# A change to a kernel

A Trainium2 kernel in raw Bass. Each change is traced through the code before it is run; then its result is given, and at the end why.

## The inputs

From the reference program:

~~~python
kernel_name = 'mk_gnn_resnorm_d4_gnn_r8_3c7a00'
~~~

The reference program's inputs, by name, type and shape:

~~~text
x: float32 [6250, 128]
src: int32 [100000]
dst: int32 [100000]
edge_attr_8: float32 [100000, 8]
edge_weight: float32 [100000]
L0_gnn_W1: float32 [128, 128]
L0_gnn_b1: float32 [128]
L0_gnn_W2: float32 [128, 128]
L0_gnn_b2: float32 [128]
L0_gnn_W3: float32 [128, 128]
L0_gnn_b3: float32 [128]
L0_gnn_Wl: float32 [128, 128]
L0_gnn_bl: float32 [128]
L1_gnn_W1_self: float32 [128, 128]
L1_gnn_W1_neigh: float32 [128, 128]
L1_gnn_b1: float32 [128]
L1_gnn_W2_self: float32 [128, 128]
L1_gnn_W2_neigh: float32 [128, 128]
L1_gnn_b2: float32 [128]
L2_gnn_enc_w1: float32 [128, 128]
L2_gnn_enc_b1: float32 [128]
L2_gnn_enc_w2: float32 [128, 128]
L2_gnn_enc_b2: float32 [128]
L2_gnn_conv_w: float32 [5, 128, 128]
L2_gnn_gru_wih: float32 [384, 128]
L2_gnn_gru_whh: float32 [384, 128]
L2_gnn_gru_bih: float32 [384]
L2_gnn_gru_bhh: float32 [384]
L2_gnn_dec_w1: float32 [128, 128]
L2_gnn_dec_b1: float32 [128]
L2_gnn_dec_w2: float32 [128, 128]
L2_gnn_dec_b2: float32 [128]
L3_gnn_W: float32 [128, 128]
L3_gnn_b: float32 [128]
~~~

## The kernel

This version passes the check below. Parts that the changes do not touch are left out, as marked.

~~~python
from collections import namedtuple
from contextlib import ExitStack, contextmanager
import concourse.bass as bass
from concourse import mybir
F32, BF16, F16 = mybir.dt.float32, mybir.dt.bfloat16, mybir.dt.float16
I32, U16 = mybir.dt.int32, mybir.dt.uint16
ALU, ACT, AX = mybir.AluOpType, mybir.ActivationFunctionType, mybir.AxisListType.X
ds = bass.ds
P = 128
D = 128
N = 6250
E = 100000
CHUNKS = -(-N // P)
NP = CHUNKS * P
TAIL = N - (CHUNKS - 1) * P
STEPS = 5
EPS = 1e-5
ARENA = 49000
TB = 16
B = P * TB
NB = -(-E // B)
TILES = NB * TB
EDGES = TILES * P
EQ_PAIR = (TB + 1) * P
EQ_FAR = TB * P
EQ_SLOT = EQ_FAR * (TB // 2 + 1)
DUMP = NP * NP
SPARE = P * TB
ZONES = 24
FILL_FROM = 1
HALF_UP = (CHUNKS + 1) // 2
KEY_BIT = 0x20000000
BANK = 512
UC = 4
UNITS = -(-CHUNKS // UC)
PAD = UNITS * UC
BLOCKS = UNITS
SWEEPS = ((0, 4, 0), (4, 3, 4), (7, 3, 0), (10, 3, 4))
SPLIT = len(SWEEPS) - 1
SLOT = 4 * BANK
LAP = 8
LAPS = (CHUNKS - 1) // LAP
USED0 = LAP
LN_SCALE = 1024.0
WEIGHTS = ("W1", "W2", "W3T", "Wl", "W1s", "W1n", "W2s", "W2n", "E1T", "E2T", "D1T", "D2T", "L3W",
           "wihT0", "wihT1", "wihT2", "whhT0", "whhT1", "whhT2", "cT0", "cT1", "cT2", "cT3", "cT4")
ROWS = ("b1", "b2", "bl", "sb1", "sb2", "db2", "b4")
COLS = ("b3", "eb1", "eb2", "bi0", "bi1", "bi2", "bh0", "bh1", "bh2", "db1")
def block_width(b):
    return min(BANK, NP - b * BANK)
def walk(eng, lead, main, after):
    lead(0, 0)
    main(0, 0)
    with eng.Fori(0, (UNITS - 1) // 2) as i:
        for q in (1, 0):
            j = 2 * i + (2 - q)
            lead(j, q)
            after(2 * i + (1 - q), 1 - q)
            main(j, q)
    after(UNITS - 1, 0)
def nothing(j, q):
    pass
class Count:
    def __init__(self, eng, sem):
        self.eng, self.sem, self.n, self.over = eng, sem, 0, None
    def mark(self, ins):
        ins.then_inc(self.sem, 1)
        self.n += 1
    def value(self, back=0):
        n = self.n - back
        return n if self.over is None else self.over[0] * self.over[1] + n
    def wait(self, back=0):
        self.eng.wait_ge(self.sem, self.value(back))
    @contextmanager
    def loop(self, start, end, per):
        base = self.n
        with self.eng.Fori(start, end) as i:
            self.over, self.n = (i, per), base - start * per
            yield i
            assert self.n == base - start * per + per, (self.n, base, per)
        self.over, self.n = None, base + (end - start) * per
Programs = namedtuple("Programs", "sync scalar gpsimd vector tensor")
def carve(arena):
    at = [0]
    def take(parts, shape, dtype):
        size = 1
        for s in shape:
            size *= s
        words = -(-size * (2 if dtype in (BF16, F16, U16) else 4) // 32) * 8
        ap = arena[0:parts, at[0]:at[0] + words]
        at[0] += words
        assert at[0] <= arena.shape[1], at[0]
        if dtype != F32:
            ap = ap.bitcast(dtype)
        ap = ap[:, 0:size]
        if len(shape) > 1:
            names = "abcd"[:len(shape)]
            ap = ap.rearrange(f"p ({' '.join(names)}) -> p {' '.join(names)}",
                              **{n: s for n, s in zip(names, shape)})
        return ap
    return take, at
def build_adjacency(nc, io, sems, persist, take, at, psum, c_added):
    W_adj, C_adj, keys = (io[k] for k in ("W_adj", "C_adj", "keys"))
    idx, cnt, deg, ident, zero, wsum = (persist[k] for k in ("idx", "cnt", "deg", "ident", "zero", "wsum"))
    zones, ready, pool_tick, built, w_added = (persist[k] for k in ("zones", "ready", "pool_tick", "built", "w_added"))
    psS = psum[:, 0:2, :]
    psD = psum[:, 3, :]
    psZ, psN, psR = psum[0:ZONES, 4, 0:P], psum[0:NB, 5, 0:P], psum[0:SPLIT, 6, 0:NB]
    Eq = take(P, [2, EQ_SLOT], BF16)
    end = at[0]
    at[0] -= EQ_SLOT // 2
# ... lines 112 to 114 left out
    row_ends = take(P, [2, TILES], I32)
    row_key, row_tmp = take(P, [TILES], I32), take(P, [TILES], I32)
    dst_f = take(P, [TILES], F32)
    at[0] = end
    key, flip, spare = (take(P, [TILES], I32) for _ in range(3))
    spare0 = take(P, [TB], I32)
    dlo, dhi = take(P, [TILES], BF16), take(P, [TILES], BF16)
    V = take(P, [TILES, 4], BF16)
    ones = take(P, [16], BF16)
# ... lines 124 to 128 left out
    ohl, ohh, ohv = take(P, [2, TB, P], BF16), take(P, [2, TB, CHUNKS], BF16), take(P, [2, TB, 4, CHUNKS], BF16)
    total, more = take(P, [2, TB], F32), take(P, [TB], F32)
    mask = take(P, [TB], I32)
    far, near_ = take(P, [ZONES], F32), take(P, [NB], F32)
    farthest, nearest, order = take(ZONES, [1], F32), take(NB, [1], F32), take(NB, [1], F32)
    limits, needed = take(NB, [SPLIT], F32), take(NB, [SPLIT], F32)
    last_of = take(SPLIT, [1], F32)
    names = "rows_in edges_in ramps ident_set zero_set key_set keys_out far_set far_turned zones_set row_used " \
            "equal_set own_set batch_counted cell_set dve_step merged hot_set dump_zeroed x_pad_set needed_set needed_turned"
    s = {n: sems(n) for n in names.split()}
    row_in = [sems(f"row_in{i}") for i in range(2)]
    w_zeroed = [sems(f"w_zeroed{i}") for i in range(2)]
    c_zeroed = [sems(f"c_zeroed{i}") for i in range(2)]
    loaded = persist["loaded"]
    def row_start(j):
        return j * EQ_PAIR if j < TB // 2 else (TB - 1 - j) * EQ_PAIR + (j + 1) * P
    def block_of(j, i):
        at = row_start(j) + (i - j) * P
        return slice(at, at + P)
    def own_at(i):
        return i if i < TB // 2 else TB // 2 + TB - 1 - i
    def sync(sp):
# ... lines 151 to 153 left out
        halves = ((0, HALF_UP), (HALF_UP, CHUNKS))
        C_rows = C_adj[0:DUMP, :].rearrange("(c p k) o -> p c (k o)", p=P, k=NP)
        z16 = zero.bitcast(F16)
        sp.dma_start(W_adj[DUMP:DUMP + SPARE, :].rearrange("(p c) o -> p (c o)", c=16),
                     zero[:, 0:16]).then_inc(s["dump_zeroed"], 16)
        sp.dma_start(C_adj[DUMP:DUMP + SPARE, :].rearrange("(p c) o -> p (c o)", c=16),
                     z16[:, 0:16]).then_inc(s["dump_zeroed"], 16)
        for z in range(BLOCKS):
            at_, width = z * BANK, block_width(z)
            for table, of, zeroed in ((W_rows, zero, w_zeroed), (C_rows, z16, c_zeroed)):
                for u, (c0, c1) in enumerate(halves):
                    if z:
                        sp.wait_ge(zeroed[u], 16 * z)
                    sp.dma_start(table[:, c0:c1, at_:at_ + width],
                                 of[:, 0:width].unsqueeze(1).to_broadcast([P, c1 - c0, width])) \
                        .then_inc(zeroed[u], 16)
        for u in range(2):
            sp.wait_ge(w_zeroed[u], 16 * BLOCKS)
            sp.wait_ge(c_zeroed[u], 16 * BLOCKS)
        sp.wait_ge(s["batch_counted"], 1)
        x, x_nm = io["x"], persist["x_nm"]
# ... lines 175 to 177 left out
        sp.dma_start(x_nm[0:TAIL, CHUNKS - 1, :], x[(CHUNKS - 1) * P:, :]).then_inc(loaded, 16)
        sp.dma_start(persist["weights"], io["weights"].rearrange("w p f -> p w f")).then_inc(loaded, 16)
        sp.dma_start(persist["rows"], io["rows"].rearrange("r f -> (r f)").unsqueeze(0)
                     .to_broadcast([P, len(ROWS) * D]).rearrange("p (r f) -> p r f", f=D)).then_inc(loaded, 16)
        sp.dma_start(persist["cols"], io["cols"]).then_inc(loaded, 16)
    def scalar(act):
        for to, of in ((row_ends[:, 0, :], io["src"]), (row_ends[:, 1, :], io["dst"])):
            act.dma_start(to, of.rearrange("(p t) -> p t", t=TILES)).then_inc(s["rows_in"], 16)
        for to, of in ((ends[:, 1, :], io["dst_t"]), (ends[:, 0, :], io["src_t"]), (w, io["ew_t"])):
            act.dma_start(to, of).then_inc(s["edges_in"], 16)
        act.wait_ge(s["key_set"], 1)
        act.dma_start(keys.rearrange("(p t) -> p t", t=TILES), row_key).then_inc(s["keys_out"], 16)
        act.wait_ge(s["keys_out"], 16)
        rows = keys.rearrange("(b e) -> b e", e=B)
        for b in range(NB):
            if b >= 2:
                act.wait_ge(s["row_used"], b - 1)
            act.dma_start(krow[:, b % 2, :].bitcast(I32),
                          rows[b:b + 1, :].to_broadcast([P, B])).then_inc(row_in[b % 2], 16)
    def gpsimd(pool):
        for to, step in ((ramp, 0), (pcol, 1)):
            pool.iota(to, [[1, to.shape[1]]], base=0, channel_multiplier=step,
                      allow_small_or_imprecise_dtypes=True).then_inc(s["ramps"], 1)
        pool.iota(spare0, [[1, TB]], base=0, channel_multiplier=TB).then_inc(s["ramps"], 1)
        pool.iota(rest, [[P, TILES]], base=0, channel_multiplier=1,
                  allow_small_or_imprecise_dtypes=True).then_inc(s["ramps"], 1)
        pool.memset(pool_tick, 0.0).then_inc(s["ramps"], 1)
        pool.iota(order, [[0, 1]], base=16 * TB, channel_multiplier=16 * TB,
                  allow_small_or_imprecise_dtypes=True).then_inc(s["ramps"], 1)
        for k, (first, n, _) in enumerate(SWEEPS[:SPLIT]):
            pool.memset(limits[:, k:k + 1], float((first + n) * BANK)).then_inc(s["ramps"], 1)
        pool.wait_ge(s["ramps"], 6 + SPLIT)
        pool.memset(ident, 1.0).then_inc(s["ident_set"], 1)
        pool.wait_ge(s["ident_set"], 1)
        pool.affine_select(out=ident, in_=ident, compare_op=ALU.is_equal, fill=0.0, base=0,
                           pattern=[[-1, P]], channel_multiplier=1).then_inc(s["ident_set"], 1)
        pool.wait_ge(s["dump_zeroed"], 32)
        pool.wait_ge(s["zones_set"], 1)
        for b in range(NB):
            if b <= ZONES:
                zeroed = 16 * BLOCKS if b == ZONES else \
                    pool.value_load(zones[b:b + 1, 0:1], min_val=16, max_val=16 * BLOCKS)
                for u in range(2):
                    pool.wait_ge(w_zeroed[u], zeroed)
                    if b == ZONES:
                        pool.wait_ge(c_zeroed[u], zeroed)
                pool.tensor_tensor(pool_tick[:, b + 1:b + 2], pool_tick[:, 0:1], pool_tick[:, 0:1], ALU.add)
            pool.wait_ge(s["cell_set"], b + 1)
            if b:
                pool.wait_ge(w_added, 16 * TB * b)
            for j in range(TB):
                add_column(pool, W_adj, idx, wsum, b * TB + j).then_inc(w_added, 16)
            if b >= FILL_FROM:
                c = b - FILL_FROM
                if c % TB == 0:
                    k = c // TB
                    zeroed = pool.value_load(zones[k:k + 1, 0:1], min_val=16, max_val=16 * BLOCKS)
                    for u in range(2):
                        pool.wait_ge(c_zeroed[u], zeroed)
                    pool.tensor_tensor(pool_tick[:, ZONES + 2 + k:ZONES + 3 + k], pool_tick[:, 0:1],
                                       pool_tick[:, 0:1], ALU.add)
                    if c:
                        pool.wait_ge(c_added, 16 * c)
                add_column(pool, C_adj, idx, cnt, c).then_inc(c_added, 16)
    def vector(dve):
        step = Count(dve, s["dve_step"])
        def link(ins):
            step.mark(ins)
            step.wait()
        dve.memset(zero, 0.0).then_inc(s["zero_set"], 1)
        dve.memset(persist["x_nm"][:, CHUNKS - 1:, :].rearrange("p a b -> p (a b)"), 0.0).then_inc(s["x_pad_set"], 1)
        def cells(to, of_src, of_dst, high, keep_high=None, keep_low=None):
            link(dve.tensor_scalar(to, of_src, float(CHUNKS), None, ALU.mult))
            link(dve.tensor_scalar(high, of_dst, 7, None, ALU.logical_shift_right))
            if keep_high is not None:
                dve.tensor_copy(keep_high, high)
            link(dve.tensor_tensor(to, to, high, ALU.add))
            link(dve.tensor_scalar(to, to, 7, None, ALU.logical_shift_left))
            link(dve.tensor_scalar(high, of_dst, P - 1, None, ALU.bitwise_and))
            if keep_low is not None:
                dve.tensor_copy(keep_low, high)
            link(dve.tensor_tensor(to, to, high, ALU.bitwise_or))
        dve.wait_ge(s["rows_in"], 32)
        cells(row_key, row_ends[:, 0, :], row_ends[:, 1, :], row_tmp)
        dve.tensor_scalar(row_key, row_key, KEY_BIT, None, ALU.bitwise_or).then_inc(s["key_set"], 1)
        dve.wait_ge(s["edges_in"], 48)
        link(dve.tensor_copy(dst_f, ends[:, 1, :]))
        dve.tensor_reduce(far, dst_f[:, 0:ZONES * TB].rearrange("p (b j) -> p b j", j=TB), AX, ALU.max) \
            .then_inc(s["far_set"], 1)
        dve.tensor_reduce(near_, dst_f.rearrange("p (b j) -> p b j", j=TB), AX, ALU.min) \
            .then_inc(s["far_set"], 1)
        cells(cell, ends[:, 0, :], ends[:, 1, :], tmp, dhi, dlo)
        dve.tensor_scalar(key, cell, KEY_BIT, None, ALU.bitwise_or)
        dve.wait_ge(s["far_turned"], 1)
        link(dve.tensor_reduce(farthest, psZ, AX, ALU.max))
        link(dve.tensor_copy(zones, farthest))
        link(dve.tensor_scalar(zones, zones, 9, None, ALU.logical_shift_right))
        dve.tensor_scalar(zones, zones, 16.0, 16.0, ALU.mult, ALU.add).then_inc(s["zones_set"], 1)
        dve.wait_ge(s["ramps"], 6 + SPLIT)
        dve.tensor_scalar(V[:, :, 3], rest, E - 0.5, None, ALU.is_lt)
        link(dve.tensor_scalar(spare0, spare0, DUMP, None, ALU.bitwise_or))
        link(dve.tensor_copy(spare.bitcast(U16).rearrange("p (b j) -> p b j", j=2 * TB),
                             spare0.bitcast(U16).unsqueeze(1).to_broadcast([P, NB, 2 * TB])))
        dve.tensor_tensor(flip, cell, spare, ALU.bitwise_xor)
        link(dve.tensor_copy(V[:, :, 0], w))
        link(dve.tensor_tensor(rest, w, V[:, :, 0], ALU.subtract))
# ... lines 284 to 287 left out
        dve.tensor_copy(rampb, ramp)
        link(dve.tensor_scalar(upto, ramp, pcol[:, 0:1], None, ALU.is_ge))
        keyf = key.bitcast(F32)
        def compare(b, slot):
            dve.wait_ge(row_in[slot], 16 * (b // 2 + 1))
            if b >= 2:
                dve.wait_ge(s["batch_counted"], b - 1)
            for j in range(TB):
                at = row_start(j)
                ins = dve.tensor_scalar(Eq[:, slot, at:at + (TB - j) * P], krow[:, slot, j * P:],
                                        keyf[:, b * TB + j:b * TB + j + 1], None, ALU.is_equal, ALU.add,
                                        accum_out=total[:, slot, j:j + 1])
            ins.then_inc(s["row_used"], 1)
            dve.tensor_tensor(ohl[:, slot], rampb.unsqueeze(1).to_broadcast([P, TB, P]),
                              dlo[:, b * TB:(b + 1) * TB].unsqueeze(2).to_broadcast([P, TB, P]), ALU.is_equal)
            dve.tensor_tensor(ohh[:, slot], rampb[:, 0:CHUNKS].unsqueeze(1).to_broadcast([P, TB, CHUNKS]),
                              dhi[:, b * TB:(b + 1) * TB].unsqueeze(2).to_broadcast([P, TB, CHUNKS]),
                              ALU.is_equal).then_inc(s["hot_set"], 1)
            dve.wait_ge(s["row_used"], b + 1)
            half = TB // 2
            near = Eq[:, slot, 0:half * EQ_PAIR].rearrange("p (r f) -> p r f", f=EQ_PAIR)[:, :, 0:P]
            far = Eq[:, slot, EQ_FAR:EQ_FAR * (half + 1)].rearrange("p (r f) -> p r f", f=EQ_FAR)[:, :, 0:P]
            for first, own in ((0, near), (half, far)):
                dve.tensor_tensor(Et[:, slot, first:first + half, :], own,
                                  upto.unsqueeze(1).to_broadcast([P, half, P]), ALU.mult)
            dve.wait_ge(s["hot_set"], b + 1)
            dve.tensor_tensor(ohv[:, slot], ohh[:, slot].unsqueeze(2).to_broadcast([P, TB, 4, CHUNKS]),
                              V[:, b * TB:(b + 1) * TB, :].unsqueeze(3).to_broadcast([P, TB, 4, CHUNKS]),
                              ALU.mult).then_inc(s["equal_set"], 1)
        def merge(b, slot):
            dve.wait_ge(s["batch_counted"], b + 1)
            sums = psS[:, slot, 0:TB * 5].rearrange("p (i c) -> p i c", c=5)
            at = slice(b * TB, (b + 1) * TB)
            dve.tensor_reduce(wsum[:, at], sums[:, :, 0:3], AX, ALU.add)
            dve.tensor_copy(cnt[:, at], sums[:, :, 3])
            dve.scalar_tensor_tensor(out=more, in0=sums[:, :, 4], scalar=-1.0, in1=total[:, slot, :], op0=ALU.mult,
                                     op1=ALU.add).then_inc(s["merged"], 1)
            dve.wait_ge(s["merged"], 3 * b + 1)
            dve.tensor_scalar(mask, more, 0.0, -1.0, ALU.is_equal, ALU.mult).then_inc(s["merged"], 1)
            dve.wait_ge(s["merged"], 3 * b + 2)
            dve.tensor_tensor(mask, mask, flip[:, at], ALU.bitwise_and).then_inc(s["merged"], 1)
            dve.wait_ge(s["merged"], 3 * b + 3)
            dve.tensor_tensor(idx[:, at], mask, spare[:, at], ALU.bitwise_xor).then_inc(s["cell_set"], 1)
        compare(0, 0)
        for b in range(NB):
            if b + 1 < NB:
                compare(b + 1, (b + 1) % 2)
            merge(b, b % 2)
            if b == 1:
                dve.wait_ge(s["far_turned"], 2)
                link(dve.tensor_reduce(nearest, psN, AX, ALU.min))
                dve.tensor_scalar(needed, limits, nearest[:, 0:1], order[:, 0:1], ALU.is_gt, ALU.mult) \
                    .then_inc(s["needed_set"], 1)
            if b == 3:
                dve.wait_ge(s["needed_turned"], 1)
                link(dve.tensor_reduce(last_of, psR, AX, ALU.max))
                link(dve.tensor_scalar(last_of, last_of, 16.0 * TB, None, ALU.max))
                dve.tensor_copy(ready, last_of).then_inc(persist["ready_set"], 1)
        parts = psD[:, 0:4 * CHUNKS].rearrange("p (c k) -> p c k", c=4)
        link(dve.tensor_copy(deg[:, 0:4, :], parts))
        link(dve.tensor_tensor(deg[:, 0, :], deg[:, 0, :], deg[:, 1, :], ALU.add))
        link(dve.tensor_tensor(deg[:, 0, :], deg[:, 0, :], deg[:, 2, :], ALU.add))
        dve.wait_ge(s["ramps"], 6 + SPLIT)
        dve.tensor_copy(ones, ones).then_inc(built, 1)
    def tensor(pe):
        pe.wait_ge(s["zero_set"], 1)
        pe.matmul(psD[:, 0:4 * CHUNKS], zero[:, 0:P], zero[:, 0:4 * CHUNKS], start=True, stop=False,
                  skip_group_check=True)
        pe.wait_ge(s["ident_set"], 2)
        pe.wait_ge(s["far_set"], 2)
        pe.transpose(psZ, far, ident).then_inc(s["far_turned"], 1)
        pe.transpose(psN, near_, ident).then_inc(s["far_turned"], 1)
        def batch(b, slot):
            pe.wait_ge(s["equal_set"], b + 1)
            if not isinstance(b, int) or b >= 2:
                pe.wait_ge(s["cell_set"], b - 1)
            for i in range(TB):
                for j in range(i + 1):
                    pe.matmul(psS[:, slot, 5 * i:5 * i + 4], Eq[:, slot, block_of(j, i)],
                              V[:, ds(b * TB + j, 1), :].rearrange("p a c -> p (a c)"),
                              start=(i == 0 and j == 0), stop=False, skip_group_check=True)
                pe.matmul(psS[:, slot, 5 * i + 4:5 * i + 5], Et[:, slot, own_at(i), :], ones[:, 0:1],
                          start=False, stop=(i == TB - 1), skip_group_check=True)
            for j in range(TB):
                ins = pe.matmul(psD[:, 0:4 * CHUNKS], ohl[:, slot, j, :],
                                ohv[:, slot, j].rearrange("p c k -> p (c k)"),
                                start=False, stop=False, skip_group_check=True)
            ins.then_inc(s["batch_counted"], 1)
        batch(0, 0)
        batch(1, 1)
        batch(2, 0)
        pe.wait_ge(s["needed_set"], 1)
        pe.transpose(psR, needed, ident[0:NB, 0:NB]).then_inc(s["needed_turned"], 1)
        with pe.Fori(1, NB // 2) as i:
            for u in range(2):
                batch(2 * i + 1 + u, 1 - u)
    return Programs(sync, scalar, gpsimd, vector, tensor)
def add_column(pool, table, idx, values, t):
    return pool.indirect_dma_start(table, bass.IndirectOffsetOnAxis(idx[:, t:t + 1], 0), values[:, t:t + 1], None,
                                   compute_op=ALU.add)
def stage_list():
    stages = [("start", None, (True, None, True)), ("gcn", 0, (True, None, True)), ("gcn", 1, (True, None, True)),
              ("gcn", 2, (False, "ln", False)),
              ("sage", 0, None), ("split", 0, (False, 0, False)),
              ("sage", 1, None), ("encode", None, None), ("split", 1, (False, 1, False))]
    stages += [("gru", n, (False, 1, False)) for n in range(STEPS - 1)]
    return stages + [("gru", STEPS - 1, None), ("decode", None, (False, "ln", True)), ("last", None, None)]
class Bases:
    def __init__(self):
        self.products = self.read = self.seconds = 1
        self.features = self.inputs = self.gates = self.norms = 0
        self.used, self.sweep, self.selfs, self.sum_dve, self.sum_act = USED0, 0, 0, 0, 0
    def advance(self, name, arg, feeds):
        has = lambda *names: UNITS if name in names else 0
        self.products += has("gcn", "sage", "gru", "decode", "last", "encode")
        self.seconds += has("sage", "split", "decode", "encode") + (UNITS if (name, arg) in
                                                           [("gcn", 2)] + [("gru", n) for n in range(STEPS - 1)] else 0)
        self.features += UNITS if feeds else 0
        self.inputs += has("gcn", "sage", "last", "split")
        self.gates += has("gru")
        self.norms += UNITS if (name, arg) in (("gcn", 2), ("sage", 1)) or name in ("decode", "last") else 0
        self.read += has("gcn", "sage", "gru", "last")
def run_layers(nc, io, sems, persist, take, at, psum, c_added):
    W_adj, C_adj = io["W_adj"], io["C_adj"]
    idx, cnt, deg, ready = (persist[k] for k in ("idx", "cnt", "deg", "ready"))
    built, w_added, ready_set = (persist[k] for k in ("built", "w_added", "ready_set"))
    top = at[0]
    ring32 = take(P, [LAP + 1, SLOT], F32)
    end = at[0]
    at[0] = top
# ... lines 418 to 431 left out
    sum_in = persist["sum_in"]
# ... lines 433 to 445 left out
    ident, ident16 = persist["ident"], take(P, [P], F16)
# ... lines 447 to 452 left out
    up, down = take(P, [2], F32), take(P, [2], F32)
    tick = take(P, [8], F32)
# ... lines 455 to 463 left out
    def unit(ap, j):
        return ap[:, ds(j * BANK, BANK)]
    def nodes(ap, j):
        return ap[:, ds(j * UC, UC), :]
    def bank_nm(b):
        return psum[:, b, :].rearrange("p (c f) -> p c f", f=D)
    def gpsimd(pool):
        for c in range(NB - FILL_FROM, TILES):
            if c % TB == 0:
                pool.wait_ge(c_added, 16 * c)
            add_column(pool, C_adj, idx, cnt, c).then_inc(c_added, 16)
        scales = 0
        for k, (name, arg, feeds) in enumerate(stages):
            if (name, arg) == ("sage", 1) or name == "decode":
                before = units_before(stages, k)
                bias = {"sage": None, "decode": row["b4"]}[name]
                def keep(j, q):
                    pool.wait_ge(s["unit_set"], j + (before + 1))
                    if bias is None:
                        ins = pool.tensor_copy(nodes(x_nm, j), unit_out[:, q])
                    else:
                        ins = pool.tensor_tensor(nodes(x_nm, j), unit_out[:, q],
                                                 bias.unsqueeze(1).to_broadcast([P, UC, D]), ALU.add)
                    ins.then_inc(s["kept"], 1)
                walk(pool, nothing, keep, nothing)
            if name == "split":
                scales += 1
                pool.wait_ge(s["ext_set"], scales)
                pool.partition_all_reduce(peak, extremes, P, bass.bass_isa.ReduceOp.absmax) \
                    .then_inc(s["peak_set"], 1)
    def sync(sp):
        used, wide_before = USED0, True
        sp.wait_ge(built, 1)
        sp.wait_ge(ready_set, 1)
        for k, (_, _, feeds) in enumerate(stages):
            if feeds is None:
# ... lines 500 to 507 left out
            for sweep, (first, n, _) in enumerate(SWEEPS):
                c0 = first * BANK
                width = min(n * BANK, NP - c0)
                def load(c, slot):
                    sp.dma_start(ring[:, slot, 0:width], table[ds(c * P, P), c0:c0 + width]) \
                        .then_inc(landed[slot], 16)
                if used > CHUNKS:
                    sp.wait_ge(s["chunk_used"], used - CHUNKS + 1)
                if added is not None:
                    sp.wait_ge(added, 16 * TILES if sweep == SPLIT else
                               sp.value_load(ready[sweep:sweep + 1, 0:1], min_val=16 * TB, max_val=16 * TILES))
                load(0, LAP)
                with sp.Fori(0, LAPS) as i:
                    for u in range(LAP):
# ... lines 522 to 534 left out
        base = Bases()
# ... lines 536 to 545 left out
            def wait_read(j, behind):
                if isinstance(j, int) and j < behind:
                    return
                if name in ("encode", "decode"):
                    pe.wait_ge(s["new_set"], j + (base_new + 1 - behind))
                else:
                    pe.wait_ge(s["products_read"], j + (base.read + 1 - behind))
# ... lines 553 to 587 left out
                def wait_second(behind):
                    if isinstance(j, int) and j < behind:
                        return
                    pe.wait_ge(s["seconds_read"], j + (base.seconds + 1 - behind))
# ... lines 592 to 642 left out
            def own_features(sweep):
                first, n, bank = SWEEPS[sweep]
                for c in range(first * UC, min((first + n) * UC, CHUNKS)):
                    to = psum[:, bank + c // UC - first, c % UC * P:c % UC * P + P]
                    for part in range(1 if wide else 2):
                        lhs = h_nm[:, c, :] if wide else h_parts[:, part, c * P:(c + 1) * P]
                        ins = pe.matmul(to, lhs, ident if wide else ident16, start=False, stop=False,
                                        skip_group_check=True)
                ins.then_inc(s["selfs_added"], 1)
# ... lines 652 to 663 left out
            def run(i, half, c0):
                for u in range(4):
                    c = c0 + u
                    need = (i * 2 + (half + (u == 3))) + (feat + 1)
                    chunk(c, 4 * half + u, 0, 16 * i + 16 * (laps + 1), False, need)
# ... lines 669 to 710 left out
        base = Bases()
# ... lines 712 to 764 left out
            def root(j):
                act.wait_ge(s["var_set"], j + (base.norms + 1))
                act.activation(std, meanvar[:, :, 1], ACT.Sqrt, bias=eps).then_inc(s["std_set"], 1)
# ... lines 768 to 825 left out
    def vector(dve):
        step = Count(dve, s["dve_step"])
        base = Bases()
        scales = 0
        def link(ins):
            step.mark(ins)
            step.wait()
        def spread(ap):
            return ap.unsqueeze(2).to_broadcast([P, UC, D])
        def along(r):
            return r.unsqueeze(1).to_broadcast([P, UC, D])
# ... lines 837 to 861 left out
        for k, (name, arg, feeds) in enumerate(stages):
# ... lines 863 to 885 left out
            def two_parts(of, j):
                hi, lo = (h_parts[:, p_, :].rearrange("p (c f) -> p c f", f=D)[:, ds(j * UC, UC), :]
                          for p_ in range(2))
                link(dve.tensor_scalar(hi, of, LN_SCALE, None, ALU.mult))
                dve.scalar_tensor_tensor(out=lo, in0=of, scalar=LN_SCALE, in1=hi, op0=ALU.mult,
                                         op1=ALU.subtract).then_inc(s["features_set"], 1)
                dve.wait_ge(s["features_set"], j + (base.features + 1))
            def out_free(j, seconds_of=True, kept_of=True):
                if isinstance(j, int) and j < 2:
                    return
                if seconds_of:
                    dve.wait_ge(s["seconds"], j + (base.seconds - 1))
                if kept_of:
                    dve.wait_ge(s["kept"], j + (kept - 1))
            def main(j, q):
# ... lines 901 to 954 left out
                elif name == "gru":
# ... lines 956 to 968 left out
                    else:
                        link(dve.tensor_tensor(diff, diff, new_n, ALU.add))
                        dve.tensor_scalar(to, diff, 0.0, None, ALU.max).then_inc(s["unit_set"], 1)
                    dve.wait_ge(s["unit_set"], j + (base_units + 1))
            def after(j, q):
                if name == "split" or (name == "gru" and feeds):
# ... lines 975 to 977 left out
                    dve.scalar_tensor_tensor(out=unit(h_parts[:, 1, :], j), in0=psum[:, bank, :],
                                             scalar=up[:, which:which + 1], in1=unit(h_parts[:, 0, :], j),
                                             op0=ALU.mult, op1=ALU.subtract).then_inc(s["seconds_read"], 1)
                    dve.wait_ge(s["seconds_read"], j + (base.seconds + 1))
                    dve.tensor_copy(tick[:, 3:4], tick[:, 1:2]).then_inc(s["features_set"], 1)
                elif name == "decode":
                    norm_at[0] = j + (base.norms + 1)
# ... lines 985 to 994 left out
            if name == "split":
                scales += 1
                link(dve.tensor_reduce(extremes[:, 0:1], h_fm[:, 0:NP], AX, ALU.max))
                dve.tensor_reduce(extremes[:, 1:2], h_fm[:, 0:NP], AX, ALU.min).then_inc(s["ext_set"], 1)
                dve.wait_ge(s["peak_set"], scales)
                link(dve.tensor_reduce(top_abs, peak, AX, ALU.max))
# ... lines 1001 to 1007 left out
                link(dve.tensor_scalar(down[:, arg:arg + 1].bitcast(I32), expo2, 23, None,
                                       ALU.logical_shift_left))
                dve.tensor_copy(tick[:, 4:5], tick[:, 1:2]).then_inc(s["consts_set"], 1)
            per = marks_per_unit(name, arg, feeds)
            start_n = step.n
# ... lines 1013 to 1046 left out
            base.advance(name, arg, feeds)
            dve.tensor_copy(tick[:, 1:2], tick[:, 1:2]).then_inc(s["dve_stage"], 1)
    return Programs(sync, scalar, gpsimd, vector, tensor)
NEXT_GRU = {("split", 1): 0} | {("gru", n): n + 1 for n in range(STEPS - 1)}
def units_before(stages, k):
    return UNITS * sum((n, a) == ("gcn", 2) or n in ("sage", "gru", "decode") for n, a, _ in stages[:k])
def new_before(stages, k):
    return 1 + UNITS * sum(n in ("encode", "gru", "decode") for n, _, _ in stages[:k])
def hi_before(stages, k):
    return UNITS * sum(n in ("split", "decode") or (n == "gru" and f is not None) for n, _, f in stages[:k])
def marks_per_unit(name, arg, feeds):
    if name == "gcn":
        return 3 if arg == 2 else 0
    return {"start": 0, "sage": 3 if arg == 1 else 1, "last": 2, "split": 0, "encode": 0,
            "gru": 3 if feeds else 4, "decode": 5}[name]
def gnn_kernel(nc, io):
    with ExitStack() as ctx:
        arena = ctx.enter_context(nc.sbuf_tensor("arena", [P, ARENA], F32))
        psum = ctx.enter_context(nc.psum_tensor("psum", [P, 8, BANK], F32))
        def sems(name):
            return ctx.enter_context(nc.semaphore(name))
        take, at = carve(arena)
        persist = dict(idx=take(P, [TILES], I32), cnt=take(P, [TILES], F16), deg=take(P, [4, CHUNKS], F32),
                       ident=take(P, [P], F32), weights=take(P, [len(WEIGHTS), D], F32),
                       rows=take(P, [len(ROWS), D], F32), cols=take(P, [len(COLS)], F32), loaded=sems("loaded"))
        start = at[0]
        persist["x_nm"] = take(P, [PAD, D], F32)
        at[0] = start
        persist["zero"] = take(P, [BANK], F32)
        at[0] = start + PAD * D
        c_added = sems("c_added")
        sum_in = take(P, [2, BANK], F32)
        persist |= dict(sum_in=sum_in, wsum=sum_in.rearrange("p a b -> p (a b)")[:, 0:TILES], zones=take(ZONES, [1], I32), ready=take(SPLIT, [1], I32),
                        pool_tick=take(P, [ZONES + 6], F32), built=sems("built"), w_added=sems("w_added"),
                        ready_set=sems("ready_set"))
        top = at[0]
        build = build_adjacency(nc, io, sems, persist, take, at, psum, c_added)
        at[0] = top
# ... lines 1085 to 1088 left out
            def _(sp):
                build.sync(sp)
                layers.sync(sp)
            @block.scalar
            def _(act):
                build.scalar(act)
                layers.scalar(act)
            @block.gpsimd
            def _(pool):
                build.gpsimd(pool)
                layers.gpsimd(pool)
            @block.vector
            def _(dve):
                build.vector(dve)
                layers.vector(dve)
            @block.tensor
            def _(pe):
                build.tensor(pe)
                layers.tensor(pe)
def kernel(**inputs):
    import numpy as np
    import concourse.bacc as bacc
    from concourse.bass_utils import run_bass_kernel_spmd
    a = {k: np.ascontiguousarray(v) for k, v in inputs.items()}
    def padded(v, fill):
        return np.concatenate([v, np.full(EDGES - E, fill, v.dtype)])
    def by_tile(v):
        return np.ascontiguousarray(v.reshape(TILES, P).T)
    wih, whh = a["L2_gnn_gru_wih"].reshape(3, D, D), a["L2_gnn_gru_whh"].reshape(3, D, D)
# ... lines 1118 to 1137 left out
    io = {n: nc.dram_tensor(f"in_{n}", v.shape, mybir.dt.from_np(v.dtype), kind="ExternalInput").ap()
          for n, v in arrays.items()}
    io["out"] = nc.dram_tensor("out", (N, D), F32, kind="ExternalOutput").ap()
    io["W_adj"] = nc.dram_tensor("W_adj", (DUMP + SPARE, 1), F32, kind="Internal").ap()
    io["C_adj"] = nc.dram_tensor("C_adj", (DUMP + SPARE, 1), F16, kind="Internal").ap()
    io["keys"] = nc.dram_tensor("keys", (EDGES,), I32, kind="Internal").ap()
# ... lines 1144 to 1147 left out
~~~

## The check

Each version is built for the chip and then run in the instruction-level simulator with its race detector on. The run must end, and the outputs must be finite and agree with the reference within bounds. A version can fail by a data race, a semaphore race, a deadlock, NaN or inf, wrong values, a read of memory that it has not written, or a refusal by the build. The simulator fills memory that was never written with NaN and refuses most reads of bytes that still belong to an earlier tile.

## Change 1, to the kernel above

~~~diff
--- before.py
+++ after.py
@@ -27,7 +27,7 @@
 DUMP = NP * NP
 SPARE = P * TB
 ZONES = 24
-FILL_FROM = 1
+PER_BATCH = 16 * TB
 HALF_UP = (CHUNKS + 1) // 2
 KEY_BIT = 0x20000000
 BANK = 512
@@ -102,10 +102,12 @@
 def build_adjacency(nc, io, sems, persist, take, at, psum, c_added):
     W_adj, C_adj, keys = (io[k] for k in ("W_adj", "C_adj", "keys"))
     idx, cnt, deg, ident, zero, wsum = (persist[k] for k in ("idx", "cnt", "deg", "ident", "zero", "wsum"))
-    zones, ready, pool_tick, built, w_added = (persist[k] for k in ("zones", "ready", "pool_tick", "built", "w_added"))
+    zones, ready, flight, pool_tick = (persist[k] for k in ("zones", "ready", "flight", "pool_tick"))
+    built, w_added, flight_set, ticked = (persist[k] for k in ("built", "w_added", "flight_set", "ticked"))
     psS = psum[:, 0:2, :]
     psD = psum[:, 3, :]
-    psZ, psN, psR = psum[0:ZONES, 4, 0:P], psum[0:NB, 5, 0:P], psum[0:SPLIT, 6, 0:NB]
+    psZ, psN, psR = psum[0:NB, 4, 0:P], psum[0:NB, 5, 0:P], psum[0:SPLIT, 6, 0:NB]
+    psF, psL = psum[0:1, 7, 0:NB], psum[0:1, 7, P:P + NB]
     Eq = take(P, [2, EQ_SLOT], BF16)
     end = at[0]
     at[0] -= EQ_SLOT // 2
@@ -115,6 +117,11 @@
     row_ends = take(P, [2, TILES], I32)
     row_key, row_tmp = take(P, [TILES], I32), take(P, [TILES], I32)
     dst_f = take(P, [TILES], F32)
+    far, near_ = take(P, [NB], F32), take(P, [NB], F32)
+    farthest, nearest, order = take(NB, [1], F32), take(NB, [1], F32), take(NB, [1], F32)
+    reach, meets, meets2, landed_by = (take(1, [2, NB], F32) if i == 0 else take(1, [NB - 1], F32) for i in range(4))
+    limits, needed = take(NB, [SPLIT], F32), take(NB, [SPLIT], F32)
+    last_of = take(SPLIT, [1], F32)
     at[0] = end
     key, flip, spare = (take(P, [TILES], I32) for _ in range(3))
     spare0 = take(P, [TB], I32)
@@ -129,10 +136,6 @@
     ohl, ohh, ohv = take(P, [2, TB, P], BF16), take(P, [2, TB, CHUNKS], BF16), take(P, [2, TB, 4, CHUNKS], BF16)
     total, more = take(P, [2, TB], F32), take(P, [TB], F32)
     mask = take(P, [TB], I32)
-    far, near_ = take(P, [ZONES], F32), take(P, [NB], F32)
-    farthest, nearest, order = take(ZONES, [1], F32), take(NB, [1], F32), take(NB, [1], F32)
-    limits, needed = take(NB, [SPLIT], F32), take(NB, [SPLIT], F32)
-    last_of = take(SPLIT, [1], F32)
     names = "rows_in edges_in ramps ident_set zero_set key_set keys_out far_set far_turned zones_set row_used " \
             "equal_set own_set batch_counted cell_set dve_step merged hot_set dump_zeroed x_pad_set needed_set needed_turned"
     s = {n: sems(n) for n in names.split()}
@@ -202,11 +205,13 @@
         pool.iota(rest, [[P, TILES]], base=0, channel_multiplier=1,
                   allow_small_or_imprecise_dtypes=True).then_inc(s["ramps"], 1)
         pool.memset(pool_tick, 0.0).then_inc(s["ramps"], 1)
-        pool.iota(order, [[0, 1]], base=16 * TB, channel_multiplier=16 * TB,
+        pool.iota(order, [[0, 1]], base=1, channel_multiplier=1,
+                  allow_small_or_imprecise_dtypes=True).then_inc(s["ramps"], 1)
+        pool.iota(landed_by, [[PER_BATCH, NB // 2], [0, 2]], base=0, channel_multiplier=0,
                   allow_small_or_imprecise_dtypes=True).then_inc(s["ramps"], 1)
         for k, (first, n, _) in enumerate(SWEEPS[:SPLIT]):
             pool.memset(limits[:, k:k + 1], float((first + n) * BANK)).then_inc(s["ramps"], 1)
-        pool.wait_ge(s["ramps"], 6 + SPLIT)
+        pool.wait_ge(s["ramps"], 7 + SPLIT)
         pool.memset(ident, 1.0).then_inc(s["ident_set"], 1)
         pool.wait_ge(s["ident_set"], 1)
         pool.affine_select(out=ident, in_=ident, compare_op=ALU.is_equal, fill=0.0, base=0,
@@ -221,24 +226,11 @@
                     pool.wait_ge(w_zeroed[u], zeroed)
                     if b == ZONES:
                         pool.wait_ge(c_zeroed[u], zeroed)
-                pool.tensor_tensor(pool_tick[:, b + 1:b + 2], pool_tick[:, 0:1], pool_tick[:, 0:1], ALU.add)
+                waited(pool, pool_tick, ticked, b + max(0, b - 3))
             pool.wait_ge(s["cell_set"], b + 1)
-            if b:
-                pool.wait_ge(w_added, 16 * TB * b)
+            batches_before(pool, w_added, flight, flight_set, pool_tick, ticked, b, min(b, ZONES) + 1)
             for j in range(TB):
-                add_column(pool, W_adj, idx, wsum, b * TB + j).then_inc(w_added, 16)
-            if b >= FILL_FROM:
-                c = b - FILL_FROM
-                if c % TB == 0:
-                    k = c // TB
-                    zeroed = pool.value_load(zones[k:k + 1, 0:1], min_val=16, max_val=16 * BLOCKS)
-                    for u in range(2):
-                        pool.wait_ge(c_zeroed[u], zeroed)
-                    pool.tensor_tensor(pool_tick[:, ZONES + 2 + k:ZONES + 3 + k], pool_tick[:, 0:1],
-                                       pool_tick[:, 0:1], ALU.add)
-                    if c:
-                        pool.wait_ge(c_added, 16 * c)
-                add_column(pool, C_adj, idx, cnt, c).then_inc(c_added, 16)
+                add_column(pool, W_adj, idx, wsum, b * TB + j).then_inc(w_added[b % 2], 16)
     def vector(dve):
         step = Count(dve, s["dve_step"])
         def link(ins):
@@ -262,18 +254,22 @@
         dve.tensor_scalar(row_key, row_key, KEY_BIT, None, ALU.bitwise_or).then_inc(s["key_set"], 1)
         dve.wait_ge(s["edges_in"], 48)
         link(dve.tensor_copy(dst_f, ends[:, 1, :]))
-        dve.tensor_reduce(far, dst_f[:, 0:ZONES * TB].rearrange("p (b j) -> p b j", j=TB), AX, ALU.max) \
+        dve.tensor_reduce(far, dst_f.rearrange("p (b j) -> p b j", j=TB), AX, ALU.max) \
             .then_inc(s["far_set"], 1)
         dve.tensor_reduce(near_, dst_f.rearrange("p (b j) -> p b j", j=TB), AX, ALU.min) \
             .then_inc(s["far_set"], 1)
         cells(cell, ends[:, 0, :], ends[:, 1, :], tmp, dhi, dlo)
         dve.tensor_scalar(key, cell, KEY_BIT, None, ALU.bitwise_or)
-        dve.wait_ge(s["far_turned"], 1)
-        link(dve.tensor_reduce(farthest, psZ, AX, ALU.max))
+        dve.wait_ge(s["ramps"], 7 + SPLIT)
+        dve.wait_ge(s["far_turned"], 2)
+        dve.tensor_reduce(farthest, psZ, AX, ALU.max).then_inc(s["needed_set"], 1)
+        link(dve.tensor_reduce(nearest, psN, AX, ALU.min))
+        dve.tensor_scalar(needed, limits, nearest[:, 0:1], order[:, 0:1], ALU.is_gt, ALU.mult) \
+            .then_inc(s["needed_set"], 1)
         link(dve.tensor_copy(zones, farthest))
         link(dve.tensor_scalar(zones, zones, 9, None, ALU.logical_shift_right))
         dve.tensor_scalar(zones, zones, 16.0, 16.0, ALU.mult, ALU.add).then_inc(s["zones_set"], 1)
-        dve.wait_ge(s["ramps"], 6 + SPLIT)
+        dve.wait_ge(s["ramps"], 7 + SPLIT)
         dve.tensor_scalar(V[:, :, 3], rest, E - 0.5, None, ALU.is_lt)
         link(dve.tensor_scalar(spare0, spare0, DUMP, None, ALU.bitwise_or))
         link(dve.tensor_copy(spare.bitcast(U16).rearrange("p (b j) -> p b j", j=2 * TB),
@@ -288,6 +284,21 @@
         dve.tensor_copy(rampb, ramp)
         link(dve.tensor_scalar(upto, ramp, pcol[:, 0:1], None, ALU.is_ge))
         keyf = key.bitcast(F32)
+        dve.wait_ge(s["needed_turned"], 3)
+        link(dve.tensor_copy(reach[:, 0, :], psF))
+        link(dve.tensor_copy(reach[:, 1, :], psL))
+        link(dve.tensor_tensor(meets, reach[:, 1, 1:], reach[:, 0, :NB - 1], ALU.is_le))
+        link(dve.tensor_tensor(meets2, reach[:, 1, :NB - 1], reach[:, 0, 1:], ALU.is_le))
+        link(dve.tensor_tensor(meets, meets, meets2, ALU.mult))
+        link(dve.tensor_scalar(meets, meets, float(PER_BATCH), None, ALU.mult))
+        link(dve.tensor_tensor(meets, meets, landed_by, ALU.add))
+        dve.tensor_copy(flight, meets).then_inc(flight_set, 1)
+        link(dve.tensor_reduce(last_of, psR, AX, ALU.max))
+        link(dve.tensor_scalar(last_of, last_of, 2.0, None, ALU.max))
+        link(dve.tensor_copy(ready[:, 1:2], last_of))
+        link(dve.tensor_scalar(ready[:, 0:1], ready[:, 1:2], 1.0, None, ALU.add))
+        link(dve.tensor_scalar(ready, ready, 1, None, ALU.logical_shift_right))
+        dve.tensor_scalar(ready, ready, float(PER_BATCH), None, ALU.mult).then_inc(persist["ready_set"], 1)
         def compare(b, slot):
             dve.wait_ge(row_in[slot], 16 * (b // 2 + 1))
             if b >= 2:
@@ -333,21 +344,11 @@
             if b + 1 < NB:
                 compare(b + 1, (b + 1) % 2)
             merge(b, b % 2)
-            if b == 1:
-                dve.wait_ge(s["far_turned"], 2)
-                link(dve.tensor_reduce(nearest, psN, AX, ALU.min))
-                dve.tensor_scalar(needed, limits, nearest[:, 0:1], order[:, 0:1], ALU.is_gt, ALU.mult) \
-                    .then_inc(s["needed_set"], 1)
-            if b == 3:
-                dve.wait_ge(s["needed_turned"], 1)
-                link(dve.tensor_reduce(last_of, psR, AX, ALU.max))
-                link(dve.tensor_scalar(last_of, last_of, 16.0 * TB, None, ALU.max))
-                dve.tensor_copy(ready, last_of).then_inc(persist["ready_set"], 1)
         parts = psD[:, 0:4 * CHUNKS].rearrange("p (c k) -> p c k", c=4)
         link(dve.tensor_copy(deg[:, 0:4, :], parts))
         link(dve.tensor_tensor(deg[:, 0, :], deg[:, 0, :], deg[:, 1, :], ALU.add))
         link(dve.tensor_tensor(deg[:, 0, :], deg[:, 0, :], deg[:, 2, :], ALU.add))
-        dve.wait_ge(s["ramps"], 6 + SPLIT)
+        dve.wait_ge(s["ramps"], 7 + SPLIT)
         dve.tensor_copy(ones, ones).then_inc(built, 1)
     def tensor(pe):
         pe.wait_ge(s["zero_set"], 1)
@@ -357,6 +358,10 @@
         pe.wait_ge(s["far_set"], 2)
         pe.transpose(psZ, far, ident).then_inc(s["far_turned"], 1)
         pe.transpose(psN, near_, ident).then_inc(s["far_turned"], 1)
+        pe.wait_ge(s["needed_set"], 2)
+        pe.transpose(psF, farthest, ident[0:NB, 0:NB]).then_inc(s["needed_turned"], 1)
+        pe.transpose(psL, nearest, ident[0:NB, 0:NB]).then_inc(s["needed_turned"], 1)
+        pe.transpose(psR, needed, ident[0:NB, 0:NB]).then_inc(s["needed_turned"], 1)
         def batch(b, slot):
             pe.wait_ge(s["equal_set"], b + 1)
             if not isinstance(b, int) or b >= 2:
@@ -376,12 +381,25 @@
         batch(0, 0)
         batch(1, 1)
         batch(2, 0)
-        pe.wait_ge(s["needed_set"], 1)
-        pe.transpose(psR, needed, ident[0:NB, 0:NB]).then_inc(s["needed_turned"], 1)
         with pe.Fori(1, NB // 2) as i:
             for u in range(2):
                 batch(2 * i + 1 + u, 1 - u)
     return Programs(sync, scalar, gpsimd, vector, tensor)
+def waited(pool, tick, ticked, n):
+    if n:
+        pool.wait_ge(ticked, n)
+    pool.tensor_tensor(tick[:, 1:2], tick[:, 0:1], tick[:, 0:1], ALU.add).then_inc(ticked, 1)
+def batches_before(pool, added, flight, flight_set, tick, ticked, b, ticks):
+    if b >= 2:
+        pool.wait_ge(added[b % 2], PER_BATCH * (b // 2))
+    if b in (1, 2):
+        pool.wait_ge(added[(b - 1) % 2], PER_BATCH)
+    if b == 3:
+        pool.wait_ge(flight_set, 1)
+    if b >= 3:
+        before = pool.value_load(flight[0:1, b - 1:b], min_val=PER_BATCH, max_val=PER_BATCH * (NB // 2 + 1))
+        pool.wait_ge(added[(b - 1) % 2], before)
+        waited(pool, tick, ticked, ticks + b - 3)
 def add_column(pool, table, idx, values, t):
     return pool.indirect_dma_start(table, bass.IndirectOffsetOnAxis(idx[:, t:t + 1], 0), values[:, t:t + 1], None,
                                    compute_op=ALU.add)
@@ -411,6 +429,7 @@
     W_adj, C_adj = io["W_adj"], io["C_adj"]
     idx, cnt, deg, ready = (persist[k] for k in ("idx", "cnt", "deg", "ready"))
     built, w_added, ready_set = (persist[k] for k in ("built", "w_added", "ready_set"))
+    flight, flight_set, pool_tick, ticked = (persist[k] for k in ("flight", "flight_set", "pool_tick", "ticked"))
     top = at[0]
     ring32 = take(P, [LAP + 1, SLOT], F32)
     end = at[0]
@@ -468,10 +487,10 @@
     def bank_nm(b):
         return psum[:, b, :].rearrange("p (c f) -> p c f", f=D)
     def gpsimd(pool):
-        for c in range(NB - FILL_FROM, TILES):
-            if c % TB == 0:
-                pool.wait_ge(c_added, 16 * c)
-            add_column(pool, C_adj, idx, cnt, c).then_inc(c_added, 16)
+        for b in range(NB):
+            batches_before(pool, c_added, flight, flight_set, pool_tick, ticked, b, ZONES + 1 + NB - 3)
+            for j in range(TB):
+                add_column(pool, C_adj, idx, cnt, b * TB + j).then_inc(c_added[b % 2], 16)
         scales = 0
         for k, (name, arg, feeds) in enumerate(stages):
             if (name, arg) == ("sage", 1) or name == "decode":
@@ -513,9 +532,13 @@
                         .then_inc(landed[slot], 16)
                 if used > CHUNKS:
                     sp.wait_ge(s["chunk_used"], used - CHUNKS + 1)
-                if added is not None:
-                    sp.wait_ge(added, 16 * TILES if sweep == SPLIT else
-                               sp.value_load(ready[sweep:sweep + 1, 0:1], min_val=16 * TB, max_val=16 * TILES))
+                if added:
+                    least = [PER_BATCH * ((NB + 1 - u) // 2) for u in range(2)]
+                    if sweep < SPLIT:
+                        least = [sp.value_load(ready[sweep:sweep + 1, u:u + 1], min_val=PER_BATCH, max_val=most)
+                                 for u, most in enumerate(least)]
+                    for u in range(2):
+                        sp.wait_ge(added[u], least[u])
                 load(0, LAP)
                 with sp.Fori(0, LAPS) as i:
                     for u in range(LAP):
@@ -1074,11 +1097,12 @@
         at[0] = start
         persist["zero"] = take(P, [BANK], F32)
         at[0] = start + PAD * D
-        c_added = sems("c_added")
+        c_added = [sems(f"c_added{i}") for i in range(2)]
         sum_in = take(P, [2, BANK], F32)
-        persist |= dict(sum_in=sum_in, wsum=sum_in.rearrange("p a b -> p (a b)")[:, 0:TILES], zones=take(ZONES, [1], I32), ready=take(SPLIT, [1], I32),
-                        pool_tick=take(P, [ZONES + 6], F32), built=sems("built"), w_added=sems("w_added"),
-                        ready_set=sems("ready_set"))
+        persist |= dict(sum_in=sum_in, wsum=sum_in.rearrange("p a b -> p (a b)")[:, 0:TILES], zones=take(NB, [1], I32), ready=take(SPLIT, [2], I32), flight=take(1, [NB - 1], I32),
+                        pool_tick=take(P, [2], F32), ticked=sems("ticked"), built=sems("built"),
+                        w_added=[sems(f"w_added{i}") for i in range(2)],
+                        ready_set=sems("ready_set"), flight_set=sems("flight_set"))
         top = at[0]
         build = build_adjacency(nc, io, sems, persist, take, at, psum, c_added)
         at[0] = top
@@ -1111,7 +1135,8 @@
     from concourse.bass_utils import run_bass_kernel_spmd
     a = {k: np.ascontiguousarray(v) for k, v in inputs.items()}
     def padded(v, fill):
-        return np.concatenate([v, np.full(EDGES - E, fill, v.dtype)])
+        v = np.concatenate([v, np.full(EDGES - E, fill, v.dtype)]).reshape(NB, B)
+        return v[[b // 4 * 4 + (1, 3, 0, 2)[b % 4] if b < NB - 1 else b for b in range(NB)]].reshape(EDGES)
     def by_tile(v):
         return np.ascontiguousarray(v.reshape(TILES, P).T)
     wih, whh = a["L2_gnn_gru_wih"].reshape(3, D, D), a["L2_gnn_gru_whh"].reshape(3, D, D)
~~~

### Trace

1. The diff, hunk by hunk.
 - Constants: `FILL_FROM` goes, `PER_BATCH = 256` comes.
 - Build header: `flight`, `flight_set`, `ticked`; `w_added` is a pair. `psZ` has 49 partitions in bank 4; `psF` and `psL` lie in bank 7.
 - SBUF: `far`, `near_`, `order`, `limits`, `needed`, `last_of` move into the space shared with `Eq` slot 1. `reach`, `meets`, `meets2`, `landed_by` join them.
 - Pool: `order` becomes 1..49, `landed_by` is added, `ramps` reaches 10. W adds use `w_added[b % 2]`, and C adds leave this loop.
 - Vector and tensor: all statistics, transposes, `flight` and `ready` come before `compare(0, 0)`.
 - Helpers `waited` and `batches_before`.
 - Layers: the C adds of all 49 batches; sync waits on both parities.
 - Persist: `zones` [49,1], `ready` [3,2], `flight` [1,48], `pool_tick` [P,2].
 - Host: batches 0..47 are permuted by (1,3,0,2) in each four.

2. Sizes. NB = 49, TILES = 784, B = 2048. The permutation stays inside 0..47: 44..47 become 45, 47, 44, 46, and 48 stays last. So `rest < E - 0.5` still marks pads only in the last batch. The padded arrays share one order.

3. Ramps. `ramp`, `pcol`, `spare0`, `rest`, `pool_tick`, `order`, `landed_by` make 7, and three `limits` make 10. This equals `7 + SPLIT` in every wait. DVE waits for it before `needed`, so `limits` and `order` are written before their first read.

4. `landed_by` = [[256, 24], [0, 2]] gives 48 values 0,0,256,256,...,5888,5888. The destination is [1,48] and the counts agree in elements. Whether the builder wants equal rank is not shown; the Trainium skill does not say.

5. `flight` values. `meets[i]` multiplies `nearest[i+1] <= farthest[i]` by `nearest[i] <= farthest[i+1]`, the overlap of batches i and i+1. Batch b reads `flight[b-1]`. For b = 3: 256, or 512 when they meet, on `added[0]`, which counts batches 0 and 2. For b = 24: index 23, 2816 or 3072 on `added[1]`. For b = 48: 5888 or 6144 on `added[1]`, whose total is 24*256 = 6144. All lie within the 256..6400 bounds.

6. Can different increments meet one wait? Before batch b is issued, `added[b % 2] >= 256 * (b // 2)` holds, so batch b-2 has fully landed. Only one batch per semaphore is in flight, and a multiple of 256 names a finished batch. In the non-meeting case the second value was already proven before b-1 was issued. This closes the hazard of two DMAs sharing one semaphore for these batches.

7. Ticks. b = 0,1,2 wait for 0,1,2. b = 3 waits for 3, then 4. b = 4 waits for 5, then 6. b = 24 waits for 45, then 46. b = 25 waits for 25+22 = 47; b = 48 for 70. The total is 25+46 = 71, and layers begin at `ZONES + 1 + NB - 3` = 71 for b = 3. No count is short.

8. `ready`. For L = `last_of`, column 1 is L//2 and column 0 is (L+1)//2, times 256: the odd and even batches among the first L. L >= 2 gives 256 for each, the minimum; L = 49 gives 6400 and 6144, the maxima in `least`. Permuted order is harmless because `last_of` is a maximum. Every write of `ready` is linked before the next read.

9. Zones. Each of batches 0..23 waits for its own farthest band; 6249>>9 = 12 gives 208 = 16*13. At b = 24 all W and C zeroing is waited for, which precedes every moved C add. `cell_set` 49 is waited for before C adds read `idx` and `cnt`. `dump_zeroed` 32 precedes both.

10. A circular wait? DVE signals `far_set`, waits `far_turned` 2, and raises `needed_set` to 2. PE then makes three transposes, and DVE waits `needed_turned` 3. PE's `ident` needs only Pool's opening part, which waits only for its own work. Pool's wait for `flight_set` is met before any `compare`. No cycle.

11. Same-engine reads on DVE. `farthest` signals `needed_set` only, yet `zones` copies it. The linked `nearest` reduction between them completes after it in the strict FIFO, and `link` waits for that completion. `reach`, `meets` and `last_of` are each linked.

12. PSUM. `psF` and `psL` share bank 7 in different columns. The Trainium skill's PSUM page says a clearing matmul clears bits, not data, so `psF` survives. DVE reads only after all three transposes. The accumulator in bank 3 is untouched. GpSimd touches none of these.

13. Overlay with `Eq` slot 1. Its first write is `compare(1, 1)`. Before it, `needed_turned` 3 ends PE's reads, and DVE has consumed `landed_by`, `meets` and `last_of`. Pool later reads none of these tiles; its `flight` and `zones` are persistent. The new tiles take 56+56+24+104+144+16+8 = 408 words. The known row tiles take 3920 of 9216; lines 112 to 114 take the rest, so the fit is not provable. The persistent growth is 48-24 = 24 words.

14. Overlap in DRAM. The Trainium skill's DMA page warns that an accumulate beside another access of the same bytes loses an update. Real cells: disjoint dst ranges mean disjoint cells, which `meets` enforces. Spare cells: `spare0` is broadcast over NB, so position (p, j) has the same spare cell in every batch. Can batches b-1 and b both add to it? Yes, if both hold an earlier duplicate at the same (p, j); `meets` does not cover that.

15. How likely is it? If edges are dst-sorted and random, about 800,000 cells per batch and 2 million pairs give two or three duplicates per batch. A match between neighbours is then about 0.3 percent, some 15 percent over the run. Batch 48 also has 352 pads; if they share one cell, 351 spares sit in positions 1696 to 2046, and one duplicate of batch 47 there would match. The fill values and sort are left out. Values are unaffected either way because no load reads above DUMP; only a byte-exact race check could object.

16. Sync. `if added:` is true for a non-empty list. The last sweep waits for 6400 and 6144, all batches. The `sum_in` alias with `wsum` depends on unseen layer writes.

17. Weighing. Counts, parities, ticks, overlays and permutation all close. The riskiest access is the overlapped accumulate; `meets` with `wait_ge(added[(b - 1) % 2], before)` closes it for real cells but not for shared spare cells, where a data-dependent race remains possible. The forecast is a pass, with a data race as the main alternative.

Verdict before the run: it passes the check (chance of passing: 64 in 100).

### Result

The version failed with a data race.

~~~text
RaceCondition: Single-core race (core 0)
READ(W_adj) without proper synchronization with prior op WRITE(W_adj) that updates w_added0 to 352, but this READ only waited on w_added0 >= 256. Both are SDMA packets (numbered per (queue, engine) ring, over the whole run, in the order their producers registered them): prior is packet #37 on SWDGE queue 0 (qPoolDynamic) engine 7; current is packet #53 on SWDGE queue 0 (qPoolDynamic) engine 7: same ring (engine 7), but no packet from #37 up to (not including) #53 carries DMB, and a bit on the later packet itself orders nothing before it. Remedy: DMB on the earlier packet (or one between them)  [cut]
Prior Instruction I-8523 :  PL DMACopy out=[dt.float32@W_adj_set:[[1, 39340032], [1, 1]]] in=[dt.float32@arena_set+12181:[[49000, 128], [1, 1]], dt.int32@arena_set+37:[[49000, 128], [1, 1]], R[Pool_last_index_8521]] queue=qPoolDynamic mode=Copy oob_is_err=True cce_op=AluOpType.add single_packet=False ant_dge_precooked=False  update:S[w_added0]+=16
Current Instruction I-8599 :  PL DMACopy out=[dt.float32@W_adj_set:[[1, 39340032], [1, 1]]] in=[dt.float32@arena_set+12197:[[49000, 128], [1, 1]], dt.int32@arena_set+53:[[49000, 128], [1, 1]], R[Pool_last_index_8597]] queue=qPoolDynamic mode=Copy oob_is_err=True cce_op=AluOpType.add single_packet=False ant_dge_precooked=False  update:S[w_added1]+=16
~~~

## Trying a fix

Step 14 found this. Columns 37 and 53 are j = 5 of batches 2 and 3, which share spare cells; I-8599 waited only `w_added0 >= 256`, I-8523 raises it to 352. The C adds share `idx`. Neighbouring batches need separate spares, preserving the overlap. The message is cut.

~~~diff
--- before.py
+++ after.py
@@ -26,5 +26,5 @@
 EQ_SLOT = EQ_FAR * (TB // 2 + 1)
 DUMP = NP * NP
-SPARE = P * TB
+SPARE = 2 * P * TB
 ZONES = 24
 PER_BATCH = 16 * TB
@@ -125,5 +125,5 @@
     at[0] = end
     key, flip, spare = (take(P, [TILES], I32) for _ in range(3))
-    spare0 = take(P, [TB], I32)
+    spare0 = take(P, [2 * TB], I32)
     dlo, dhi = take(P, [TILES], BF16), take(P, [TILES], BF16)
     V = take(P, [TILES, 4], BF16)
@@ -158,8 +158,8 @@
         C_rows = C_adj[0:DUMP, :].rearrange("(c p k) o -> p c (k o)", p=P, k=NP)
         z16 = zero.bitcast(F16)
-        sp.dma_start(W_adj[DUMP:DUMP + SPARE, :].rearrange("(p c) o -> p (c o)", c=16),
-                     zero[:, 0:16]).then_inc(s["dump_zeroed"], 16)
-        sp.dma_start(C_adj[DUMP:DUMP + SPARE, :].rearrange("(p c) o -> p (c o)", c=16),
-                     z16[:, 0:16]).then_inc(s["dump_zeroed"], 16)
+        sp.dma_start(W_adj[DUMP:DUMP + SPARE, :].rearrange("(p c) o -> p (c o)", c=2 * TB),
+                     zero[:, 0:2 * TB]).then_inc(s["dump_zeroed"], 16)
+        sp.dma_start(C_adj[DUMP:DUMP + SPARE, :].rearrange("(p c) o -> p (c o)", c=2 * TB),
+                     z16[:, 0:2 * TB]).then_inc(s["dump_zeroed"], 16)
         for z in range(BLOCKS):
             at_, width = z * BANK, block_width(z)
@@ -202,5 +202,5 @@
             pool.iota(to, [[1, to.shape[1]]], base=0, channel_multiplier=step,
                       allow_small_or_imprecise_dtypes=True).then_inc(s["ramps"], 1)
-        pool.iota(spare0, [[1, TB]], base=0, channel_multiplier=TB).then_inc(s["ramps"], 1)
+        pool.iota(spare0, [[1, 2 * TB]], base=0, channel_multiplier=2 * TB).then_inc(s["ramps"], 1)
         pool.iota(rest, [[P, TILES]], base=0, channel_multiplier=1,
                   allow_small_or_imprecise_dtypes=True).then_inc(s["ramps"], 1)
@@ -273,6 +273,9 @@
         dve.tensor_scalar(V[:, :, 3], rest, E - 0.5, None, ALU.is_lt)
         link(dve.tensor_scalar(spare0, spare0, DUMP, None, ALU.bitwise_or))
-        link(dve.tensor_copy(spare.bitcast(U16).rearrange("p (b j) -> p b j", j=2 * TB),
-                             spare0.bitcast(U16).unsqueeze(1).to_broadcast([P, NB, 2 * TB])))
+        spare16, first16 = spare.bitcast(U16), spare0.bitcast(U16)
+        paired = NB // 2 * 4 * TB
+        link(dve.tensor_copy(spare16[:, 0:paired].rearrange("p (b j) -> p b j", j=4 * TB),
+                             first16.unsqueeze(1).to_broadcast([P, NB // 2, 4 * TB])))
+        link(dve.tensor_copy(spare16[:, paired:2 * TILES], first16[:, 0:2 * TB]))
         dve.tensor_tensor(flip, cell, spare, ALU.bitwise_xor)
         link(dve.tensor_copy(V[:, :, 0], w))
~~~

Even batches use the first 16 spares of each partition and odd batches the other 16; batch b-2 has landed before b starts, so each set has one user. Spare offsets reach 4095, below the 14 clear low bits of `DUMP`, and both tables zero all 4096. `spare0` grows 16 words, less than the 136 moved away. The main risk is a hidden later fault, such as `sum_in` over `wsum` in unseen lines. Chance of passing: 80 in 100.

The patched version passed the check.

The pass confirms that separate spare cells for even and odd batches end the race, as they would on a chip, where the patched version was not run. That the changed host order, sync waits and C adds are sound rests on this check's inputs. Overlap is kept; `SPARE` doubles. The forecast's "136 moved away" is 128 words (24 + 56 + 24 + 16 + 8), still above 16.

## Why change 1 failed

The rule comes from the Trainium skill's DMA page: an accumulate reads its destination and writes it later, so another access of the same bytes must wait for its semaphore. `meets` compares real dst ranges only and never reads `spare`. Before the change, `pool.wait_ge(w_added, 16 * TB * b)` protected the spare cells too.

On a chip an addition could be lost, but only in a dump cell past DUMP; the printed load of `table[ds(c * P, P), c0:c0 + width]` takes none. The output would likely be unharmed (not run).

The trace in hindsight. Step 14 found the cause. Step 15 went wrong: it put the collision at "some 15 percent over the run" from assumed random edges, though neither the inputs nor their duplicates are printed. It then set the fault aside because "only a byte-exact race check could object", although the check described runs with a race detector on. Step 17 forecast a pass on that estimate.

Step 6 holds: its "This closes the hazard of two DMAs sharing one semaphore" is a claim about the counts. It does not settle which addresses two batches on different semaphores may share. The patched version kept those counts and the conditional wait, and changed only the spare cells. The tick and ramp counts of steps 3 and 7 recount correctly.

To carry over. When a full wait between batches of accumulating scatters becomes a conditional one, check that the condition covers every address a batch can name, dump cells included; a harmless value does not excuse an unordered access from a race detector.
